# Decayed linear attention with group norm, then expert-choice mixture of experts

A Trainium2 kernel in raw Bass, and a series of changes to it. Each change is traced through the code, then its result is given.

The attention block pipelines 32 items: in trip b the engines project item b + 1, form scores and chunk states for item b, and project and group-normalize item b - 1 and add its residual. Each trip has sixteen jobs, four in each of four 128-token chunks; the tensor engine fills PSUM banks, the vector engine masks scores into `s_sb` and builds the decayed `state` tensors, the scalar engine evacuates banks, and the gpsimd engine forms norm factors and values. Counting semaphores such as `s_ready`, `av_done`, `kv_read`, `st_ready` and `y_ready` order the engines, with fixed increments per item. Softmaxed gate scores are transposed into `rows`, sixteen rounds of top-eight pick 128 tokens per item and expert in each of two groups of items, and the expert block gathers those tokens, runs the split-precision MLP and scatter-adds the result.

## The inputs

The reference program's inputs, by name, type and shape:

~~~text
L0_attn_x: float32 [32, 512, 256]
L0_attn_Wq: float32 [256, 256]
L0_attn_bq: float32 [256]
L0_attn_Wk: float32 [256, 256]
L0_attn_bk: float32 [256]
L0_attn_Wv: float32 [256, 256]
L0_attn_bv: float32 [256]
L0_attn_Wo: float32 [256, 256]
L0_attn_bo: float32 [256]
L0_attn_gamma: float32 [256]
L0_attn_beta: float32 [256]
L0_ffn_gate_w: float32 [256, 8]
L0_ffn_w1: float32 [8, 256, 1024]
L0_ffn_w2: float32 [8, 1024, 256]
~~~

## The kernel

This version passes the check below. Parts that the changes do not touch are left out, as marked.

~~~python
from contextlib import ExitStack
import concourse.bass as bass
from concourse import mybir
F32 = mybir.dt.float32
F32R = mybir.dt.float32r
I32 = mybir.dt.int32
U32 = mybir.dt.uint32
ALU = mybir.AluOpType
ACT = mybir.ActivationFunctionType
AX = mybir.AxisListType
P = 128
B, S, D = 32, 512, 256
HEADS, HD = 16, 16
E, FF = 8, 1024
CAP = 2 * S // E
DH = D // P
TT = S // P
FT = FF // P
PAIRS = P // (2 * HD)
DECAY = 0.95
EPS = 1e-5
MAGIC = 1597463007.0
NEWTON = 3
JOBS = TT * PAIRS
SUM_AT = (2, 2, 10)
STATE_AT = (2, 3, 10)
STATS_AT = 3
MOMENTS_AT, MEANS_AT = 4, 5
ROUND_AT = 11
ROWS_AT = 9
RS = 2 + 4 * NEWTON
LS = RS + 2
GRP = 4
NG = B // GRP
BE = B * E
C_ID, C_MASK, C_G, C_BD, C_QD, C_PAR, C_PPAR, C_KD, C_OFF, C_N = \
    0, 128, 256, 384, 512, 640, 642, 644, 645, 647
V_BQ, V_BK, V_BO, V_GA, V_BE, V_N = 0, 2, 4, 6, 8, 10
def wait_apart(eng, sem, value, passed):
    eng.wait_ge(sem, value)
    if not isinstance(value, int):
        eng.sem_inc(passed, 1)
def rsqrt_steps(eng, var, ve, r, a, chain, base, passed):
    k = 0
    def step(ins):
        nonlocal k
        k += 1
        ins.then_inc(chain, 1)
        wait_apart(eng, chain, base + k, passed)
    step(eng.tensor_scalar(ve, var, EPS, None, ALU.add))
    step(eng.tensor_scalar(r.bitcast(I32), ve.bitcast(I32), -0.5, MAGIC, ALU.mult, ALU.add))
    for _ in range(NEWTON):
# ... lines 53 to 56 left out
class Routing:
    GB = P // E
    ROUNDS = CAP // 8
    LOG2E = 1.4426950408889634
    LN2_HI, LN2_LO = 0.693359375, -2.12194440054690581e-4
    ROUND = 12582912.0
    COEF = [1 / 5040, 1 / 720, 1 / 120, 1 / 24, 1 / 6, 0.5, 1.0, 1.0]
    STEPS = 19
    ODD = 10
    LAST_PASS_ROUNDS = 4
    STEP_ROUNDS = 4
    LAST_STEP = (ROUNDS - LAST_PASS_ROUNDS) // STEP_ROUNDS
    def __init__(self, ctx, nc, cst):
        def sb(name, shape, dt=F32):
            return ctx.enter_context(nc.sbuf_tensor(name, shape, dt))
        def sem(name):
            return ctx.enter_context(nc.semaphore(name))
        self.cst = cst
        self.score = sb("gate_scores", [P, TT, BE])
        self.t, self.q, self.n, self.r, self.pw = (sb(f"softmax_{n}", [P, TT, 2 * E]) for n in "tqnrw")
        self.red = sb("softmax_red", [P, TT, 2])
        self.rows = [sb("rows0", [P, S]), sb("rows1", [P, S])]
        self.best = sb("best", [P, 8])
        self.besti = sb("best_index", [P, 8], U32)
        self.top = sb("top", [P, CAP])
        self.topi = sb("topi", [P, CAP], U32)
        self.topf = sb("topf", [P, CAP])
        self.pT = sb("top_p", [P, BE])
        self.idxT = sb("top_idx", [P, BE], U32)
        self.soft = sem("softmax_step")
        self.rows_mm = sem("rows_mm")
        self.rows_ready = sem("rows_ready")
        self.max_ready = sem("max_ready")
        self.index_ready = sem("index_ready")
        self.replaced = sem("replaced")
        self.kept = sem("kept")
        self.top_float = sem("top_float")
        self.top_ready = sem("top_ready")
        self.top_mm = sem("top_mm")
        self.chosen = sem("chosen")
    def softmax_step(self, dve, pair, k, scored):
        def experts(ap):
            return ap.rearrange("p t (b e) -> p t b e", e=E)
# ... lines 100 to 103 left out
        if k == 0:
            wait_apart(dve, scored, 2 * TT * pair + 2 * TT, self.passed)
        else:
            dve.wait_ge(self.soft, self.STEPS * pair + k)
        if k == 0:
# ... lines 109 to 111 left out
        elif k == 2:
            ins = dve.tensor_scalar(t, t, -87.0, None, ALU.max)
        elif k == 3:
            ins = dve.tensor_scalar(n, t, self.LOG2E, self.ROUND, ALU.mult, ALU.add)
        elif k == 4:
            ins = dve.tensor_scalar(n, n, self.ROUND, None, ALU.subtract)
        elif k == 5:
            ins = dve.scalar_tensor_tensor(r, n, -self.LN2_HI, t, ALU.mult, ALU.add)
        elif k == 6:
            ins = dve.scalar_tensor_tensor(r, n, -self.LN2_LO, r, ALU.mult, ALU.add)
        elif k == 7:
            ins = dve.tensor_scalar(q, r, self.COEF[0], None, ALU.mult)
        elif k < 14:
            ins = dve.scalar_tensor_tensor(q, q, self.COEF[k - 7], r, ALU.add, ALU.mult)
# ... lines 126 to 135 left out
        ins.then_inc(self.soft, 1)
    def turn_rows(self, pe, g, bank):
        pe.wait_ge(self.soft, self.STEPS * self.GB // 2 * (g + 1))
        for t in range(TT):
            last = pe.transpose(bank[:, t * P:(t + 1) * P], self.score[:, t, g * P:(g + 1) * P],
                                self.cst[:, C_ID:C_ID + P])
        last.then_inc(self.rows_mm, 1)
    def take_rows(self, dve, g, bank):
        dve.wait_ge(self.rows_mm, g + 1)
        dve.tensor_copy(self.rows[0][:], bank[:]).then_inc(self.rows_ready, 1)
    def top_eight(self, dve, g, k, par):
        wait_apart(dve, self.rows_ready, g + 1, self.passed)
        wait_apart(dve, self.replaced, self.ROUNDS * g + k, self.passed)
        wait_apart(dve, self.kept, 2 * (self.ROUNDS * g + k), self.passed)
        dve.max(self.best[:], self.rows[par][:]).then_inc(self.max_ready, 1)
    def their_index(self, dve, g, k, par):
        wait_apart(dve, self.max_ready, self.ROUNDS * g + k + 1, self.passed)
        dve.max_index(self.besti[:], self.best[:], self.rows[par][:]).then_inc(self.index_ready, 1)
    def strike(self, dve, g, k, par):
        dve.match_replace(self.rows[1 - par][:], self.best[:], self.rows[par][:],
                          -1.0).then_inc(self.replaced, 1)
        col = bass.ds(8 * k, 8)
        if g:
            dve.wait_ge(self.top_mm, g)
        dve.tensor_copy(self.top[:, col], self.best[:]).then_inc(self.kept, 1)
        wait_apart(dve, self.index_ready, self.ROUNDS * g + k + 1, self.passed)
        dve.tensor_copy(self.topi[:, col], self.besti[:]).then_inc(self.kept, 1)
    def whole_round(self, dve, g, k):
        self.top_eight(dve, g, k, k % 2)
        self.their_index(dve, g, k, k % 2)
        self.strike(dve, g, k, k % 2)
    def as_float(self, dve, g):
        dve.wait_ge(self.kept, 2 * self.ROUNDS * (g + 1))
        dve.tensor_copy(self.topf[:], self.topi[:]).then_inc(self.top_float, 1)
        dve.wait_ge(self.top_float, g + 1)
        dve.tensor_scalar(self.topf[:], self.topf[:], self.cst[:, C_OFF + g:C_OFF + g + 1], None,
                          ALU.add).then_inc(self.top_ready, 1)
    def turn_top(self, pe, g, bank):
        pe.wait_ge(self.top_ready, g + 1)
        ident = self.cst[:, C_ID:C_ID + P]
        pe.transpose(bank[:, 0:P], self.top[:], ident)
        pe.transpose(bank[:, P:2 * P], self.topf[:], ident).then_inc(self.top_mm, 1)
    def take_top(self, dve, g, bank):
        dve.wait_ge(self.top_mm, g + 1)
        dve.tensor_copy(self.pT[:, g * P:(g + 1) * P], bank[:, 0:P]).then_inc(self.chosen, 1)
        dve.tensor_copy(self.idxT[:, g * P:(g + 1) * P], bank[:, P:2 * P]).then_inc(self.chosen, 1)
def attention_block(nc, x, xn_d, out, wq, wk, wv, wo, gw, w1, bvr, cst_d, vec_d, cst, vec,
                    route, s1, w_in, res, out_stored):
    with ExitStack() as ctx:
        def sb(name, shape, dt=F32):
            return ctx.enter_context(nc.sbuf_tensor(name, shape, dt))
        def ps(name):
            return ctx.enter_context(nc.psum_tensor(name, [P, 512], F32))
        def sem(name):
            return ctx.enter_context(nc.semaphore(name))
        VG = D + 2 * E
        wst = s1[:].rearrange("p h (i n) -> p (h i) n", n=D).rearrange("p (i h) n -> p i h n", h=DH)
        gst_w = sb("gate_stage", [P, DH, E])
        bv = sb("bv_rows", [P, D])
        w_hi = [sb(f"w_hi{i}", [P, DH, D], F32R) for i in range(4)]
        w_lo = [sb(f"w_lo{i}", [P, DH, D], F32R) for i in range(4)]
        vg_hi = sb("vg_hi", [P, DH, VG], F32R)
        xb = [sb(f"x{i}", [P, TT, D]) for i in range(2)]
        xn = sb("xn", [P, TT, D])
        vraw = sb("v_unbiased", [P, 2, VG])
        st = sb("ln_stats", [P, TT, 6])
        mv = sb("ln_mv", [P, TT, 2])
        ln_ve, ln_r, ln_a, ln_m = (sb(f"ln_{n}", [P, TT]) for n in ("ve", "r", "a", "m"))
        x_hi = sb("x_hi", [P, DH, S], F32R)
        x_lo = sb("x_lo", [P, DH, S], F32R)
        q32 = sb("q32", [P, DH, S])
        k32 = sb("k32", [P, DH, S])
        q_hi = [sb(f"q_hi{i}", [P, DH, 2, S], F32R) for i in range(2)]
        q_lo = [sb(f"q_lo{i}", [P, DH, 2, S], F32R) for i in range(2)]
        k_hi = [sb(f"k_hi{i}", [P, DH, 2, S], F32R) for i in range(2)]
        k_lo = [sb(f"k_lo{i}", [P, DH, 2, S], F32R) for i in range(2)]
        qd = [sb(f"q_decayed{i}", [P, DH, S]) for i in range(2)]
        kn = [sb(f"k_natural{i}", [P, TT - 1, D]) for i in range(2)]
        v = [sb(f"v{i}", [P, TT, D]) for i in range(2)]
        vm = [sb(f"v_parity{i}", [P, TT, 2, D]) for i in range(2)]
        s_sb = [sb(f"s_sb{i}", [P, DH, 2, P]) for i in range(4)]
        kvt = sb("kv_masked", [P, DH, P])
        state = [sb(f"state{i}", [P, DH, P]) for i in range(TT - 1)]
        a_hi = sb("a_hi", [P, DH, S], F32R)
        a_lo = sb("a_lo", [P, DH, S], F32R)
        o32 = sb("o32", [P, DH, S])
        ost = sb("o_stats", [P, DH, 6])
        gm = sb("g_moments", [P, DH, 2])
        gs = sb("g_means", [P, DH, 2])
        gn_ve, gn_r, gn_a, gn_m, gn_s, gn_b = (sb(f"gn_{n}", [P, DH]) for n in ("ve", "r", "a", "m", "s", "b"))
        yT = sb("yT", [P, DH, S])
        fb = [ps("front0"), ps("front1")]
        sbk = [ps("scores0"), ps("scores1")]
        cb = [ps("misc0"), ps("misc1")]
        ob = [ps("attn0"), ps("attn1")]
        pool_passed = sem("pool_passed")
        dve_passed = sem("dve_passed")
        route.passed = dve_passed
        consts_in = sem("consts_in")
        w_split = sem("w_split")
        vm_zero = sem("vm_zero")
        x_in = [sem("x_in0"), sem("x_in1")]
        ln_st = sem("ln_st")
# ... lines 239 to 261 left out
        s_ready = sem("s_ready")
        av_done = sem("av_done")
        ahi_ready = sem("ahi_ready")
        alo_ready = sem("alo_ready")
# ... lines 266 to 283 left out
        def parity(p, of=C_PAR):
            return cst[:, of + p:of + p + 1]
        kdec = cst[:, C_KD:C_KD + 1]
        def repeat(ap, n):
            return ap.unsqueeze(1).broadcast_to([P, n, ap.shape[1]])
# ... lines 289 to 291 left out
        def passes(eng, one):
            MID = Routing.GB
# ... lines 294 to 306 left out
        def has(b):
            return not isinstance(b, int) or 0 <= b < B
        def least(value):
            return max(value, 0) if isinstance(value, int) else value
        block = ctx.enter_context(nc.Block())
        @block.sync
        def _(sp):
            sp.dma_start(xb[0][:], x_v[0]).then_inc(x_in[0], 16)
            sp.dma_start(cst[:], cst_d).then_inc(consts_in, 16)
            sp.dma_start(vec[:], vec_d).then_inc(consts_in, 16)
            sp.dma_start(bv[:], bvr).then_inc(consts_in, 16)
# ... lines 318 to 323 left out
            def normed(l, par):
                sp.wait_ge(xn_ready, TT * l + TT)
                sp.dma_start(xn_v[l], xn[:]).then_inc(xn_stored, 16)
                if has(l + 2):
                    sp.dma_start(xb[par][:], x_v[l + 2]).then_inc(x_in[par], 16)
            normed(0, 0)
            def one(b, par):
                if has(b - 2):
                    sp.wait_ge(res_ready, 2 * b - 2)
                    sp.dma_start(out_v[b - 2], res[:]).then_inc(out_stored, 16)
                if has(b - 1):
                    sp.wait_ge(out_stored, least(16 * b - 16))
                    sp.dma_start(res[:], x_v[b - 1]).then_inc(res_in, 16)
                if has(b + 2):
                    normed(b + 2, par)
# ... lines 339 to 343 left out
        def _(pool):
            for i in range(2):
                pool.memset(vm[i][:], 0.0).then_inc(vm_zero, 1)
            def ln_factor(l):
                wait_apart(pool, ln_mv, TT * l + TT, pool_passed)
                pool.tensor_scalar(ln_m[:], mv[:, :, 0], -1.0, None, ALU.mult).then_inc(ln_chain, 1)
                rsqrt_steps(pool, mv[:, :, 1], ln_ve[:], ln_r[:], ln_a[:], ln_chain, LS * l + 1,
                            pool_passed)
# ... lines 352 to 355 left out
            def one(b, par):
                f, fp, a = b + 1, 1 - par, b - 1
                if has(b + 2):
                    ln_factor(b + 2)
                if has(f):
                    for h in range(DH):
                        pool.wait_ge(qk32, 4 * f + h + 1)
                        pool.tensor_tensor(qd[fp][:, h, :].rearrange("p (c i) -> p c i", c=TT),
                                           q32[:, h, :].rearrange("p (c i) -> p c i", c=TT),
                                           repeat(qdec, TT), ALU.mult).then_inc(qd_ready, 1)
                if has(a):
                    pool.wait_ge(gs_ready, a + 1)
                    n = 0
                    def step(ins):
                        nonlocal n
                        n += 1
                        ins.then_inc(gn_ready, 1)
                        wait_apart(pool, gn_ready, 5 * a + n, pool_passed)
                    step(pool.tensor_tensor(gn_m[:], gs[:, :, 0], gs[:, :, 0], ALU.mult))
                    step(pool.tensor_tensor(gn_m[:], gs[:, :, 1], gn_m[:], ALU.subtract))
                    rsqrt_steps(pool, gn_m[:], gn_ve[:], gn_r[:], gn_a[:], gn_chain, RS * a,
                                pool_passed)
                    pool.wait_ge(y_ready, 2 * a)
                    step(pool.tensor_tensor(gn_s[:], gn_r[:], vec[:, V_GA:V_GA + DH], ALU.mult))
                    step(pool.tensor_tensor(gn_m[:], gs[:, :, 0], gn_s[:], ALU.mult))
                    step(pool.tensor_tensor(gn_b[:], vec[:, V_BE:V_BE + DH], gn_m[:], ALU.subtract))
                if has(f):
                    for t in range(TT):
                        wait_apart(pool, v_out, TT * f + t + 1, pool_passed)
                        pool.tensor_tensor(route.score[:, t, bass.ds(f * E, E)], vraw[:, t % 2, D:D + E],
                                           vraw[:, t % 2, D + E:], ALU.add).then_inc(scored, 1)
                        pool.tensor_tensor(v[fp][:, t, :], vraw[:, t % 2, 0:D], bv[:], ALU.add).then_inc(v_ready, 1)
                        wait_apart(pool, v_ready, TT * f + t + 1, pool_passed)
                        for o in range(2):
                            pool.tensor_copy(
                                vm[fp][:, t, o, :].rearrange("p (r a d) -> p r a d", a=2, d=HD)[:, :, o, :],
                                v[fp][:, t, :].rearrange("p (r a d) -> p r a d", a=2, d=HD)[:, :, o, :]
                            ).then_inc(vm_ready, 1)
            passes(pool, one)
        @block.scalar
        def _(act):
            act.wait_ge(consts_in, 16 * 8)
            for i in range(4):
                act.activation((vg_hi[:, :, 0:D] if i == 2 else w_hi[i][:]), wst[:, i], ACT.Copy).then_inc(w_split, 1)
            act.activation(vg_hi[:, :, D:D + E], gst_w[:], ACT.Copy).then_inc(w_split, 1)
            def norm(l, par, t):
                if t == 0:
                    act.wait_ge(ln_chain, LS * l + LS)
                    act.wait_ge(xn_stored, 16 * l)
                    act.wait_ge(xnt_ready, 2 * l)
                act.activation(xn[:, t, :], xb[par][:, t, :], ACT.Identity, scale=ln_r[:, t:t + 1],
                               bias=ln_m[:, t:t + 1]).then_inc(xn_ready, 1)
            for t in range(TT):
                norm(0, 0, t)
            def one(b, par):
                f, fp, a = b + 1, 1 - par, b - 1
                if has(a):
                    act.wait_ge(av_done, TT * a + TT)
                    for h in range(DH):
                        act.activation(a_hi[:, h, :], ob[h][:], ACT.Copy).then_inc(ahi_ready, 1)
                if has(f):
                    for h in range(DH):
                        act.wait_ge(xnt_ready, 2 * f + h + 1)
                        act.activation(x_hi[:, h, :], fb[h][:], ACT.Copy).then_inc(xhi_ready, 1)
                if has(a):
                    for h in range(DH):
                        act.wait_ge(wo_mm, 2 * a + h + 1)
                        act.activation(o32[:, h, :], fb[h][:], ACT.Identity,
                                       bias=vec[:, V_BO + h:V_BO + h + 1]).then_inc(o_ready, 1)
                if has(f):
                    for j in range(4):
                        h = j % 2
                        src, hi, bias, of = ((q32, q_hi, V_BQ, C_PAR), (k32, k_hi, V_BK, C_PPAR))[j // 2]
                        act.wait_ge(qk_mm, 4 * f + j + 1)
                        act.activation(src[:, h, :], fb[h][:], ACT.Identity,
                                       bias=vec[:, bias + h:bias + h + 1]).then_inc(qk32, 1)
                        act.wait_ge(qk32, 4 * f + j + 1)
                        act.activation(hi[fp][:, h, 0, :], src[:, h, :], ACT.Copy, scale=parity(0, of))
                        act.activation(hi[fp][:, h, 1, :], src[:, h, :], ACT.Copy,
                                       scale=parity(1, of)).then_inc(qk_hi, 1)
                for t in range(TT):
                    if has(f):
                        act.wait_ge(v_mm, TT * f + t + 1)
                        act.wait_ge(v_ready, least(TT * f + t - 1))
                        act.activation(vraw[:, t % 2, :], fb[t % 2][:, 0:VG], ACT.Copy).then_inc(v_out, 1)
                    if has(b + 2):
                        norm(b + 2, par, t)
                    if t == 2 and has(a):
                        act.wait_ge(gn_ready, 5 * a + 5)
                        act.wait_ge(yt_mm, 2 * a)
                        for h in range(DH):
                            act.activation(yT[:, h, :], o32[:, h, :], ACT.Identity, scale=gn_s[:, h:h + 1],
                                           bias=gn_b[:, h:h + 1]).then_inc(y_ready, 1)
                if has(f):
                    act.wait_ge(kt_ready, 2 * f + 1)
                    act.activation(kn[fp][:, 0:2, :], fb[0][:].rearrange("p (c d) -> p c d", c=2), ACT.Copy,
                                   scale=kdec).then_inc(kn_ready, 1)
                    act.wait_ge(kt_ready, 2 * f + 2)
                    act.activation(kn[fp][:, 2, :], fb[1][:, 0:D], ACT.Copy, scale=kdec).then_inc(kn_ready, 1)
            passes(act, one)
        @block.vector
        def _(dve):
            def stats(l, k, par):
                dve.wait_ge(x_in[par], 16 * k + 16)
# ... lines 460 to 462 left out
                for t in range(TT):
                    dve.bn_aggr(mv[:, t, :], st[:, t, :]).then_inc(ln_mv, 1)
            stats(0, 0, 0)
            dve.wait_ge(consts_in, 16 * 8)
            dve.wait_ge(w_split, 5)
            for i in range(4):
                hi = vg_hi[:, :, 0:D] if i == 2 else w_hi[i][:]
                dve.tensor_tensor(w_lo[i][:], wst[:, i], hi.bitcast(F32), ALU.subtract).then_inc(w_split, 1)
            dve.tensor_tensor(vg_hi[:, :, D + E:], gst_w[:], vg_hi[:, :, D:D + E].bitcast(F32),
                              ALU.subtract).then_inc(w_split, 1)
            def state_step(b, c):
                dve.wait_ge(kv_ready, 3 * b + c + 1)
                dst = state[0] if c == 0 else kvt
                dve.tensor_tensor(dst[:], cb[c % 2][:, 0:D].rearrange("p (h d) -> p h d", h=DH),
                                  repeat(bdm, DH), ALU.mult).then_inc(kv_read, 1)
                dve.wait_ge(kv_read, 3 * b + c + 1)
                if c:
                    dve.scalar_tensor_tensor(state[c][:], state[c - 1][:], DECAY ** P, kvt[:],
                                             ALU.mult, ALU.add).then_inc(st_ready, 1)
                    dve.wait_ge(st_ready, 2 * b + c)
            def masked(b, n):
                dve.wait_ge(s_mm, 16 * b + n + 1)
                dve.wait_ge(av_done, TT * b + n // PAIRS)
                dve.tensor_tensor(s_sb[n % 4][:].rearrange("p h a i -> p (h a) i"),
                                  sbk[n % 2][:].rearrange("p (g i) -> p g i", g=4),
                                  repeat(mask, 4), ALU.mult).then_inc(s_ready, 1)
            def a_split(a, h):
                dve.wait_ge(ahi_ready, 2 * a + h + 1)
                dve.tensor_tensor(a_lo[:, h, :], ob[h][:], a_hi[:, h, :].bitcast(F32),
                                  ALU.subtract).then_inc(alo_ready, 1)
            def x_split(f, h):
                dve.wait_ge(xhi_ready, 2 * f + h + 1)
                dve.tensor_tensor(x_lo[:, h, :], fb[h][:], x_hi[:, h, :].bitcast(F32),
                                  ALU.subtract).then_inc(xlo_ready, 1)
            def qk_split(f, fp, j):
                h = j % 2
# ... lines 499 to 504 left out
            def group_moments(a):
                for h in range(DH):
                    dve.wait_ge(o_ready, 2 * a + h + 1)
                    dve.bn_stats(ost[:, h, :], o32[:, h, :]).then_inc(ost_ready, 1)
                wait_apart(dve, ost_ready, 2 * a + 2, dve_passed)
                for h in range(DH):
# ... lines 511 to 515 left out
            def residual(a, j):
                dve.wait_ge(res_in, 16 * a + 16)
                dve.wait_ge(yt_mm, 2 * a + j + 1)
                r = res[:, 2 * j:2 * j + 2, :]
                dve.tensor_tensor(r, fb[j][:].rearrange("p (t c) -> p t c", t=2), r,
                                  ALU.add).then_inc(res_ready, 1)
            def one(b, par, k, group=None):
                f, fp, a = b + 1, 1 - par, b - 1
                for n in range(JOBS):
                    if has(b):
                        if n in STATE_AT:
                            state_step(b, STATE_AT.index(n))
                        masked(b, n)
                    if n == 0 and has(a):
                        a_split(a, 0)
                        a_split(a, 1)
                    if n in (1, 2) and has(f):
                        x_split(f, n - 1)
                    if n == STATS_AT and has(b + 2):
                        stats(b + 2, k + 1, par)
                    if n == MOMENTS_AT and has(a):
                        group_moments(a)
                    if n == MEANS_AT + 1 and has(a):
                        dve.wait_ge(gst_mm, a + 1)
                        dve.tensor_copy(gs[:].rearrange("p h s -> p (h s)"), cb[1][:, 0:2 * DH]).then_inc(gs_ready, 1)
                    if 0 <= n - 6 < 4 and has(f):
                        qk_split(f, fp, n - 6)
                    if par and has(b):
                        if n >= JOBS - Routing.ODD:
                            route.softmax_step(dve, k, n - (JOBS - Routing.ODD), scored)
                    elif not par and has(b - 1):
                        if n < Routing.STEPS - Routing.ODD:
                            route.softmax_step(dve, k - 1, n + Routing.ODD, scored)
                    if group == 0:
                        if n == ROWS_AT and isinstance(b, int) and b == MID:
                            route.take_rows(dve, 0, cb[0])
                        if n == ROUND_AT:
                            route.top_eight(dve, 0, b - MID, par)
                        if n == ROUND_AT + 1:
                            route.their_index(dve, 0, b - MID, par)
                        if n == ROUND_AT + 2:
                            route.strike(dve, 0, b - MID, par)
                    if group == 1:
                        if n == 0:
                            route.as_float(dve, 0)
                        if n == 2:
                            route.take_top(dve, 0, sbk[1])
                        if n == ROWS_AT + 1:
                            route.take_rows(dve, 1, sbk[0])
                            for r in range(Routing.LAST_PASS_ROUNDS // 2):
                                route.whole_round(dve, 1, r)
                    if n in (13, 14) and has(a):
                        residual(a, n - 13)
                    if n == JOBS - 1 and group == 1:
                        for r in range(Routing.LAST_PASS_ROUNDS // 2, Routing.LAST_PASS_ROUNDS):
                            route.whole_round(dve, 1, r)
            MID = Routing.GB
# ... lines 573 to 587 left out
        def _(pe):
            pe.wait_ge(w_split, 10)
            def product(dst, terms):
                for i, (w, m) in enumerate(terms):
                    last = pe.matmul(dst, w, m, start=i == 0, stop=i == len(terms) - 1)
                return last
            def three(hi, lo, mhi, mlo):
                return [(hi, mhi), (hi, mlo), (lo, mhi)]
            def front(b, f, fp, n):
                h = n % 2
                bank = fb[h]
                if n < 2:
                    pe.wait_ge(xn_ready, TT * f + TT)
                    pe.wait_ge(kn_ready, least(2 * b + h + 1))
                    for t in range(TT):
                        last = pe.transpose(bank[:, t * P:(t + 1) * P], xn[:, t, h * P:(h + 1) * P], ident)
                    last.then_inc(xnt_ready, 1)
                elif 4 <= n < 8:
# ... lines 606 to 608 left out
                    if j < 2:
                        pe.wait_ge(o_ready, least(2 * b - 2 + j + 1))
                    else:
                        pe.wait_ge(qk32, 4 * f + j - 1)
# ... lines 613 to 616 left out
                elif 8 <= n < 12:
# ... lines 618 to 623 left out
                    for c in range(DH):
                        pe.matmul(bank[:, 0:VG], x_hi[:, c, toks], vg_hi[:, c, :], start=c == 0, stop=False,
                                  skip_group_check=True)
                        pe.matmul(bank[:, 0:D], x_hi[:, c, toks], w_lo[2][:, c, :], start=False, stop=False,
                                  skip_group_check=True)
                        last = pe.matmul(bank[:, 0:VG], x_lo[:, c, toks], vg_hi[:, c, :], start=False,
                                         stop=c == DH - 1, skip_group_check=True)
                    last.then_inc(v_mm, 1)
                elif n >= 14:
                    j = n - 14
                    pe.wait_ge(v_out, TT * f + j + 3)
                    pe.wait_ge(res_ready, least(2 * b - 2 + j + 1))
                    for c in (0, 1) if j == 0 else (2,):
                        for g in range(DH):
                            last = pe.transpose(bank[:, (c - 2 * j) * D + g * P:(c - 2 * j) * D + (g + 1) * P],
                                                k32[:, g, c * P:(c + 1) * P], ident)
                    last.then_inc(kt_ready, 1)
            def back(b, a, n):
                j = n % 2
                if 2 <= n < 4:
# ... lines 644 to 646 left out
                    elif has(b):
                        pe.wait_ge(kn_ready, 2 * b + j + 1)
                    else:
                        pe.wait_ge(res_ready, 2 * b - 3 + j)
                    cols = slice(j * P, (j + 1) * P)
                    product(fb[j][:], [p for c in range(DH) for p in
                                       three(w_hi[3][:, c, cols], w_lo[3][:, c, cols],
                                             a_hi[:, c, :], a_lo[:, c, :])]).then_inc(wo_mm, 1)
                if n == MEANS_AT:
                    pe.wait_ge(gm_ready, 2 * a + 2)
                    pe.wait_ge(kv_read, min(3 * b + 2, 3 * B) if isinstance(b, int) else 3 * b + 2)
                    pe.matmul(cb[1][:, 0:2 * DH], gones, gm[:].rearrange("p h s -> p (h s)"),
                              start=True, stop=True).then_inc(gst_mm, 1)
                if 12 <= n < 14:
                    pe.wait_ge(y_ready, 2 * a + 2)
                    if has(b + 1):
                        pe.wait_ge(v_out, TT * (b + 1) + j + 3)
                    for t in range(2):
                        for h in range(DH):
                            last = pe.transpose(fb[j][:, t * D + h * P:t * D + (h + 1) * P],
                                                yT[:, h, (2 * j + t) * P:(2 * j + t + 1) * P], ident)
                    last.then_inc(yt_mm, 1)
            def scores(b, par, n):
                c, p = n // PAIRS, n % PAIRS
                pe.wait_ge(s_ready, least(16 * b + n - 1))
                rows = slice(64 * (p // 2), 64 * (p // 2) + 64)
                toks = slice(c * P, (c + 1) * P)
                for h in range(DH):
                    last = product(sbk[n % 2][:, h * 2 * P:(h + 1) * 2 * P],
                                   three(k_hi[par][rows, h, p % 2, toks], k_lo[par][rows, h, p % 2, toks],
                                         q_hi[par][rows, h, :, toks], q_lo[par][rows, h, :, toks]))
                last.then_inc(s_mm, 1)
            def chunk_state(b, par, c):
# ... lines 680 to 684 left out
                elif c == 1:
                    pe.wait_ge(gs_ready, least(b - 1))
                else:
                    pe.wait_ge(kv_read, 3 * b + 1)
                    if isinstance(b, int) and b == Routing.GB:
                        pe.wait_ge(route.rows_ready, 1)
                for h in range(DH):
                    last = pe.matmul(cb[c % 2][:, h * P:(h + 1) * P], kn[par][:, c, h * P:(h + 1) * P],
                                     v[par][:, c, h * P:(h + 1) * P], start=True, stop=True)
                last.then_inc(kv_ready, 1)
            def values(b, par, c):
                toks = slice(c * P, (c + 1) * P)
                if c == 0:
                    pe.wait_ge(alo_ready, 2 * b)
                else:
                    if c == 1:
                        pe.wait_ge(kv_read, 3 * b + 1)
                    else:
                        pe.wait_ge(st_ready, 2 * b + c - 1)
                    for h in range(DH):
                        pe.matmul(ob[h][:, toks], state[c - 1][:, h, :], qd[par][:, h, toks], start=True, stop=False,
                                  skip_group_check=True)
                pe.wait_ge(vm_ready, 2 * TT * b + 2 * c + 2)
                pe.wait_ge(s_ready, 16 * b + PAIRS * (c + 1))
                for h in range(DH):
                    for a in range(2):
                        for p in range(PAIRS):
                            rows = slice(32 * p, 32 * p + 32)
                            last = pe.matmul(ob[h][rows, toks], vm[par][:, c, a, h * P + 32 * p:h * P + 32 * p + 32],
                                             s_sb[p][:, h, a, :], start=(c == 0 and a == 0), stop=a == 1,
                                             skip_group_check=True)
                last.then_inc(av_done, 1)
            def one(b, par):
                f, fp, a = b + 1, 1 - par, b - 1
                if has(b):
                    pe.wait_ge(qk_lo, 4 * b + 4)
                for n in range(JOBS):
                    if has(b):
                        for c in range(TT - 1):
                            if n == SUM_AT[c]:
                                chunk_state(b, par, c)
                        scores(b, par, n)
                    if n == 0 and has(a):
                        values(a, 1 - par, TT - 1)
                    if has(b) and n and n % PAIRS == 0:
                        values(b, par, n // PAIRS - 1)
                    if has(f):
                        front(b, f, fp, n)
                    if has(a):
                        back(b, a, n)
                    if isinstance(b, int) and b == Routing.GB and n == ROWS_AT:
                        pe.wait_ge(kv_read, 3 * b + 1)
                        route.turn_rows(pe, 0, cb[0])
                    if isinstance(b, int) and b == B and n == 1:
                        pe.wait_ge(s_ready, 16 * B)
                        route.turn_top(pe, 0, sbk[1])
                    if isinstance(b, int) and b == B and n == ROWS_AT:
                        route.turn_rows(pe, 1, sbk[0])
            passes(pe, one)
def expert_block(nc, xn_d, out, w1, w2, cst, route, s1, w_in, out_stored):
    with ExitStack() as ctx:
        def sb(name, shape, dt=F32):
            return ctx.enter_context(nc.sbuf_tensor(name, shape, dt))
        def ps(name):
            return ctx.enter_context(nc.psum_tensor(name, [P, 512], F32))
        def sem(name):
            return ctx.enter_context(nc.semaphore(name))
        SL = GRP * CAP
# ... lines 753 to 787 left out
        PIECES = NG
# ... lines 789 to 804 left out
            def load(e):
                sp.dma_start(s1[:], w1_v[e]).then_inc(w_in, 16)
                sp.dma_start(s2[:], w2_v[e]).then_inc(w_in, 16)
            sp.dma_start(s2[:], w2_v[0]).then_inc(w_in, 16)
            def one(e, par, first, last):
                if not last:
                    if first:
                        sp.wait_ge(first_lo, 4)
                    else:
                        sp.wait_ge(w_lo, PIECES * e)
                    load(e + 1)
            experts(sp, one)
        @block.gpsimd
        def _(pool):
            W = DH * FF // PIECES
            def split(e, par, j):
# ... lines 821 to 823 left out
                for s_, hi, lo in flat:
                    last = pool.tensor_copy(hi[:, bass.ds(j * W, W)], s_[:, bass.ds(j * W, W)])
                last.then_inc(w_hi, 1)
                wait_apart(pool, w_hi, PIECES * e - PIECES + j + 1, passed)
                for s_, hi, lo in flat:
                    last = pool.tensor_tensor(lo[:, bass.ds(j * W, W)], s_[:, bass.ds(j * W, W)],
                                              hi[:, bass.ds(j * W, W)].bitcast(F32), ALU.subtract)
                last.then_inc(w_lo, 1)
            def take(dst, ready, e, g, n):
                pool.tensor_copy(dst[:].rearrange("p (b o) -> p b o", o=1),
                                 idx_v[:, bass.ds(g * GRP, GRP), bass.ds(e, 1)]).then_inc(ready, 1)
                wait_apart(pool, ready, n + 1, passed)
# ... lines 836 to 842 left out
            def scatter(e, g, n):
# ... lines 844 to 846 left out
                for k in range(GRP):
                    pool.indirect_dma_start(out_rows, bass.IndirectOffsetOnAxis(sidx[:, k:k + 1], 0), y[:, k, :],
                                            None, compute_op=ALU.add).then_inc(scattered, 16)
            gather(0, 0, 0)
            def one(e, par, first, last):
                n0 = NG * e
                gather(e, 1, n0 + 1)
                if first:
                    pool.wait_ge(out_stored, 16 * B)
                else:
                    scatter(e - 1, NG - 1, n0 - 1)
                if not last:
                    wait_apart(pool, w_in, 32 * e + 64, passed)
                    wait_apart(pool, y_mm, GRP * NG * e, passed)
                    split(e + 1, 1 - par, 0)
                if first:
                    for g in range(1, NG // 2 - 1):
                        gather(e, g + 1, g + 1)
                        scatter(e, g - 1, g - 1)
                        split(e + 1, 1 - par, g)
                    pool.wait_ge(route.chosen, 4)
                with pool.Fori(NG // 2 - 1 if first else 1, NG - 1) as g:
                    gather(e, g + 1, n0 + g + 1)
                    scatter(e, g - 1, n0 + g - 1)
                    if not last:
                        split(e + 1, 1 - par, g)
                if not last:
                    gather(e + 1, 0, n0 + NG)
                scatter(e, NG - 2, n0 + NG - 2)
                if not last:
                    split(e + 1, 1 - par, NG - 1)
# ... lines 878 to 889 left out
            def transposed(n):
                for h in range(DH):
                    act.wait_ge(xt_mm, 2 * n + h + 1)
                    act.activation(xt_hi[:, h, :], tb[h][:], ACT.Copy).then_inc(xth, 1)
# ... lines 894 to 904 left out
            def one(e, par, first, last):
                n0 = NG * e
                transposed(n0)
                if not first:
                    weighted(e - 1, NG - 1, n0 - 1)
                hidden(n0)
                with act.Fori(1, NG) as g:
                    transposed(n0 + g)
                    weighted(e, g - 1, n0 + g - 1)
                    hidden(n0 + g)
                if last:
                    weighted(e, NG - 1, n0 + NG - 1)
# ... lines 917 to 985 left out
            def one(e, par, first, last):
                n0 = NG * e
                transposes(n0)
                if first:
                    pe.wait_ge(first_lo, 2)
                    up(par, n0)
                    pe.wait_ge(first_lo, 4)
                    for n in range(1, NG // 2):
                        transposes(n)
                        down(par, n - 1)
                        if n == Routing.LAST_STEP:
                            pe.wait_ge(xtl, 2 * n + 2)
                            route.turn_top(pe, 1, tb[0])
                        up(par, n)
                else:
                    down(1 - par, n0 - 1)
                    pe.wait_ge(w_lo, PIECES * e)
                    up(par, n0)
                with pe.Fori(NG // 2 if first else 1, NG) as g:
                    transposes(n0 + g)
                    down(par, n0 + g - 1)
                    up(par, n0 + g)
                if last:
                    down(par, n0 + NG - 1)
            experts(pe, one)
def build(nc, x, wq, wk, wv, wo, gw, w1, w2, bvr, cst_d, vec_d, out):
    xn_d = nc.dram_tensor("xn_rows", [B * S, D], F32).ap()
    with ExitStack() as ctx:
        cst = ctx.enter_context(nc.sbuf_tensor("cst", [P, C_N], F32))
        vec = ctx.enter_context(nc.sbuf_tensor("vec", [P, V_N], F32))
        route = Routing(ctx, nc, cst)
        s1 = ctx.enter_context(nc.sbuf_tensor("w1_stage", [P, DH, FF], F32))
        w_in = ctx.enter_context(nc.semaphore("w_in"))
        res = ctx.enter_context(nc.sbuf_tensor("res", [P, TT, D], F32))
        out_stored = ctx.enter_context(nc.semaphore("out_stored"))
# ... lines 1021 to 1041 left out
def kernel(L0_attn_x, L0_attn_Wq, L0_attn_bq, L0_attn_Wk, L0_attn_bk, L0_attn_Wv, L0_attn_bv, L0_attn_Wo,
# ... lines 1043 to 1046 left out
    def cols(a):
        return np.asarray(a).reshape(DH, P).T
# ... lines 1049 to 1056 left out
    args = [nc.dram_tensor(n, list(a.shape), F32, kind="ExternalInput").ap() for n, a in arrays.items()]
    out = nc.dram_tensor("out", [B, S, D], F32, kind="ExternalOutput").ap()
# ... lines 1059 to 1062 left out
~~~

## The check

Each version is built for the chip and then run in the instruction-level simulator with its race detector on. The run must end, and the outputs must be finite and agree with the reference within bounds. A version can fail by a data race (a PSUM bank conflict among them), a semaphore race, a deadlock, NaN or inf, wrong values, a read of memory that it has not written, or a refusal by the build. The simulator fills memory that was never written with NaN and refuses most reads of bytes that still belong to an earlier tile.

## Change 1, to the kernel above

~~~diff
--- before.py
+++ after.py
@@ -472,12 +472,11 @@
                               ALU.subtract).then_inc(w_split, 1)
             def state_step(b, c):
                 dve.wait_ge(kv_ready, 3 * b + c + 1)
-                dst = state[0] if c == 0 else kvt
-                dve.tensor_tensor(dst[:], cb[c % 2][:, 0:D].rearrange("p (h d) -> p h d", h=DH),
+                dve.tensor_tensor(state[c][:], cb[c % 2][:, 0:D].rearrange("p (h d) -> p h d", h=DH),
                                   repeat(bdm, DH), ALU.mult).then_inc(kv_read, 1)
                 dve.wait_ge(kv_read, 3 * b + c + 1)
                 if c:
-                    dve.scalar_tensor_tensor(state[c][:], state[c - 1][:], DECAY ** P, kvt[:],
+                    dve.scalar_tensor_tensor(state[c][:], state[c - 1][:], DECAY ** P, state[c][:],
                                              ALU.mult, ALU.add).then_inc(st_ready, 1)
                     dve.wait_ge(st_ready, 2 * b + c)
             def masked(b, n):
~~~

The change drops `kvt` as the target of the masked product in `state_step`: every chunk writes `state[c]` directly, and the decayed sum is then formed in place. Two things are to be checked: whether every `values` read of the old `state[c]` is finished before the masked product is written there, and whether each reader of `state[c]` for c above 0 waits for the decayed sum.

Each call of `values(b, par, c)` with c of 1, 2 or 3 reads `state[c - 1]` on the tensor engine, and every call ends in one `av_done` increment, four per item. On the vector queue `masked(b, 0)` precedes the first `state_step` (n = 2) and waits with `dve.wait_ge(av_done, TT * b + n // PAIRS)`, which is 4b. That count includes chunk 3 of item b - 1, and the Trainium skill's TensorE page has matmuls complete in program order. All old reads are therefore over before any product lands in `state`.

The product increments only `kv_read`; the sum increments `st_ready`, twice per item. `values` waits for `st_ready` 2b + 1 before reading `state[1]` and 2b + 2 before `state[2]`, while item b - 1 leaves the count at 2b, so a bare product satisfies neither. The sum follows `dve.wait_ge(kv_read, 3 * b + c + 1)` and reads and writes the same elements. The c = 2 sum reads `state[1]` behind the wait for 2b + 1. Both places hold.

Verdict: it passes the check.

Result: the version passed the check.

## Change 2, on top of change 1

~~~diff
--- before.py
+++ after.py
@@ -80,7 +80,7 @@
         self.besti = sb("best_index", [P, 8], U32)
         self.top = sb("top", [P, CAP])
         self.topi = sb("topi", [P, CAP], U32)
-        self.topf = sb("topf", [P, CAP])
+        self.topf = self.rows[1][:, 0:CAP]
         self.pT = sb("top_p", [P, BE])
         self.idxT = sb("top_idx", [P, BE], U32)
         self.soft = sem("softmax_step")
@@ -166,15 +166,15 @@
         self.strike(dve, g, k, k % 2)
     def as_float(self, dve, g):
         dve.wait_ge(self.kept, 2 * self.ROUNDS * (g + 1))
-        dve.tensor_copy(self.topf[:], self.topi[:]).then_inc(self.top_float, 1)
+        dve.tensor_copy(self.topf, self.topi[:]).then_inc(self.top_float, 1)
         dve.wait_ge(self.top_float, g + 1)
-        dve.tensor_scalar(self.topf[:], self.topf[:], self.cst[:, C_OFF + g:C_OFF + g + 1], None,
+        dve.tensor_scalar(self.topf, self.topf, self.cst[:, C_OFF + g:C_OFF + g + 1], None,
                           ALU.add).then_inc(self.top_ready, 1)
     def turn_top(self, pe, g, bank):
         pe.wait_ge(self.top_ready, g + 1)
         ident = self.cst[:, C_ID:C_ID + P]
         pe.transpose(bank[:, 0:P], self.top[:], ident)
-        pe.transpose(bank[:, P:2 * P], self.topf[:], ident).then_inc(self.top_mm, 1)
+        pe.transpose(bank[:, P:2 * P], self.topf, ident).then_inc(self.top_mm, 1)
     def take_top(self, dve, g, bank):
         dve.wait_ge(self.top_mm, g + 1)
         dve.tensor_copy(self.pT[:, g * P:(g + 1) * P], bank[:, 0:P]).then_inc(self.chosen, 1)
@@ -192,7 +192,7 @@
         wst = s1[:].rearrange("p h (i n) -> p (h i) n", n=D).rearrange("p (i h) n -> p i h n", h=DH)
         gst_w = sb("gate_stage", [P, DH, E])
         bv = sb("bv_rows", [P, D])
-        w_hi = [sb(f"w_hi{i}", [P, DH, D], F32R) for i in range(4)]
+        w_hi = [None if i == 2 else sb(f"w_hi{i}", [P, DH, D], F32R) for i in range(4)]
         w_lo = [sb(f"w_lo{i}", [P, DH, D], F32R) for i in range(4)]
         vg_hi = sb("vg_hi", [P, DH, VG], F32R)
         xb = [sb(f"x{i}", [P, TT, D]) for i in range(2)]
@@ -213,8 +213,7 @@
         kn = [sb(f"k_natural{i}", [P, TT - 1, D]) for i in range(2)]
         v = [sb(f"v{i}", [P, TT, D]) for i in range(2)]
         vm = [sb(f"v_parity{i}", [P, TT, 2, D]) for i in range(2)]
-        s_sb = [sb(f"s_sb{i}", [P, DH, 2, P]) for i in range(4)]
-        kvt = sb("kv_masked", [P, DH, P])
+        s_sb = [sb(f"s_sb{i}", [P, DH, 2, P]) for i in range(2 * PAIRS)]
         state = [sb(f"state{i}", [P, DH, P]) for i in range(TT - 1)]
         a_hi = sb("a_hi", [P, DH, S], F32R)
         a_lo = sb("a_lo", [P, DH, S], F32R)
@@ -223,7 +222,6 @@
         gm = sb("g_moments", [P, DH, 2])
         gs = sb("g_means", [P, DH, 2])
         gn_ve, gn_r, gn_a, gn_m, gn_s, gn_b = (sb(f"gn_{n}", [P, DH]) for n in ("ve", "r", "a", "m", "s", "b"))
-        yT = sb("yT", [P, DH, S])
         fb = [ps("front0"), ps("front1")]
         sbk = [ps("scores0"), ps("scores1")]
         cb = [ps("misc0"), ps("misc1")]
@@ -418,6 +416,7 @@
                         act.wait_ge(xnt_ready, 2 * f + h + 1)
                         act.activation(x_hi[:, h, :], fb[h][:], ACT.Copy).then_inc(xhi_ready, 1)
                 if has(a):
+                    act.wait_ge(yt_mm, 2 * a)
                     for h in range(DH):
                         act.wait_ge(wo_mm, 2 * a + h + 1)
                         act.activation(o32[:, h, :], fb[h][:], ACT.Identity,
@@ -442,9 +441,8 @@
                         norm(b + 2, par, t)
                     if t == 2 and has(a):
                         act.wait_ge(gn_ready, 5 * a + 5)
-                        act.wait_ge(yt_mm, 2 * a)
                         for h in range(DH):
-                            act.activation(yT[:, h, :], o32[:, h, :], ACT.Identity, scale=gn_s[:, h:h + 1],
+                            act.activation(o32[:, h, :], o32[:, h, :], ACT.Identity, scale=gn_s[:, h:h + 1],
                                            bias=gn_b[:, h:h + 1]).then_inc(y_ready, 1)
                 if has(f):
                     act.wait_ge(kt_ready, 2 * f + 1)
@@ -481,8 +479,8 @@
                     dve.wait_ge(st_ready, 2 * b + c)
             def masked(b, n):
                 dve.wait_ge(s_mm, 16 * b + n + 1)
-                dve.wait_ge(av_done, TT * b + n // PAIRS)
-                dve.tensor_tensor(s_sb[n % 4][:].rearrange("p h a i -> p (h a) i"),
+                dve.wait_ge(av_done, least(TT * b + n // PAIRS - 1))
+                dve.tensor_tensor(s_sb[n % (2 * PAIRS)][:].rearrange("p h a i -> p (h a) i"),
                                   sbk[n % 2][:].rearrange("p (g i) -> p g i", g=4),
                                   repeat(mask, 4), ALU.mult).then_inc(s_ready, 1)
             def a_split(a, h):
@@ -663,7 +661,7 @@
                     for t in range(2):
                         for h in range(DH):
                             last = pe.transpose(fb[j][:, t * D + h * P:t * D + (h + 1) * P],
-                                                yT[:, h, (2 * j + t) * P:(2 * j + t + 1) * P], ident)
+                                                o32[:, h, (2 * j + t) * P:(2 * j + t + 1) * P], ident)
                     last.then_inc(yt_mm, 1)
             def scores(b, par, n):
                 c, p = n // PAIRS, n % PAIRS
@@ -710,7 +708,7 @@
                         for p in range(PAIRS):
                             rows = slice(32 * p, 32 * p + 32)
                             last = pe.matmul(ob[h][rows, toks], vm[par][:, c, a, h * P + 32 * p:h * P + 32 * p + 32],
-                                             s_sb[p][:, h, a, :], start=(c == 0 and a == 0), stop=a == 1,
+                                             s_sb[PAIRS * (c % 2) + p][:, h, a, :], start=(c == 0 and a == 0), stop=a == 1,
                                              skip_group_check=True)
                 last.then_inc(av_done, 1)
             def one(b, par):
~~~

The change places `topf` in `rows[1]`, normalizes `o32` in place of `yT`, drops the `w_hi` entry at index 2, and doubles `s_sb` to eight buffers with a looser `av_done` wait. Two things are to be checked: whether that wait covers the last `values` read of each reused `s_sb` buffer, and whether `rows[1]` and `topf` are never live at the same time.

Job n = 4c + p writes `s_sb[n % (2 * PAIRS)]`, index 4(c % 2) + p, the index `values` reads. The old contents belong to the chunk two earlier, whose `values` call brings `av_done` to 4b + c - 1, exactly the count in `least(TT * b + n // PAIRS - 1)`. `state` stays covered: `state[0]` and `state[1]` are rewritten after the wait for 4b - 1, `state[2]` at n = 10 after waits for 4b.

Round 15 reads `rows[1]` and writes `rows[0]`; `as_float` waits for `kept` 32(g + 1), and the vector queue is FIFO, so those reads precede `topf`. Group 1's first strike rewrites `rows[1]` at n = 10, behind `take_top` at n = 2, which waits for the transpose of `topf` through `top_mm`.

The in-place `o32` write follows `gn_ready` 5a + 5, hence `bn_stats`; the refill waits for `yt_mm` 2a, the previous item's transposes. Index 2 of `w_hi` is served by `vg_hi`. The printed tensors total 207.5 KiB per partition, within the roughly 208 KiB on the Trainium skill's SBUF page.

Verdict: it passes the check.

Result: the version passed the check.

## Change 3, on top of change 2

~~~diff
--- before.py
+++ after.py
@@ -479,8 +479,8 @@
                     dve.wait_ge(st_ready, 2 * b + c)
             def masked(b, n):
                 dve.wait_ge(s_mm, 16 * b + n + 1)
-                dve.wait_ge(av_done, least(TT * b + n // PAIRS - 1))
-                dve.tensor_tensor(s_sb[n % (2 * PAIRS)][:].rearrange("p h a i -> p (h a) i"),
+                dve.wait_ge(av_done, TT * b + n // PAIRS)
+                dve.tensor_tensor(s_sb[n % 4][:].rearrange("p h a i -> p (h a) i"),
                                   sbk[n % 2][:].rearrange("p (g i) -> p g i", g=4),
                                   repeat(mask, 4), ALU.mult).then_inc(s_ready, 1)
             def a_split(a, h):
~~~

The change makes `masked` write `s_sb[n % 4]` and wait for `av_done` at `TT * b + n // PAIRS`, leaving the eight-buffer list and the indexing in `values` as they are. Two things are to be checked: whether `values` reads, for every chunk, the `s_sb` buffers that `masked` wrote for it, and whether the `av_done` wait protects each buffer from being overwritten early.

`masked` writes `s_sb[n % 4]`, so the sixteen jobs of an item fill only indices 0 to 3, once per chunk. `values` reads `s_sb[PAIRS * (c % 2) + p]`: chunks 0 and 2 use indices 0 to 3, chunks 1 and 3 use 4 to 7. In item 0 the tensor engine calls `values` with c = 1 at n = 8. Its wait `pe.wait_ge(s_ready, 16 * b + PAIRS * (c + 1))` asks for 8, which jobs 0 to 7 supply whichever buffers they wrote. The first score matmul (h = 0, a = 0, p = 0) then takes `s_sb[4]`, which has received no score.

Job 4c + p overwrites index p, last filled for chunk c - 1, and `values` for chunk c - 1 brings `av_done` to 4b + c, the count now awaited. That wait guards indices 0 to 3, but chunk 1's scores sit there unread. The program therefore reads never-written memory at the first odd chunk. A chip would multiply stale SBUF bytes there, so the result would be wrong on it too.

Verdict: it reads memory that it has not written, or goes out of bounds.

Result: the version read memory that it had not written, or went out of bounds.

~~~text
RuntimeError: Attempt to read data for sbuf tensor s_sb4 (id: 69) accessed memory that's uninitialized
~~~

## Change 4, to the kernel above

~~~diff
--- before.py
+++ after.py
@@ -442,9 +442,8 @@
                         norm(b + 2, par, t)
                     if t == 2 and has(a):
                         act.wait_ge(gn_ready, 5 * a + 5)
-                        act.wait_ge(yt_mm, 2 * a)
                         for h in range(DH):
-                            act.activation(yT[:, h, :], o32[:, h, :], ACT.Identity, scale=gn_s[:, h:h + 1],
+                            act.activation(o32[:, h, :], o32[:, h, :], ACT.Identity, scale=gn_s[:, h:h + 1],
                                            bias=gn_b[:, h:h + 1]).then_inc(y_ready, 1)
                 if has(f):
                     act.wait_ge(kt_ready, 2 * f + 1)
~~~

The change makes the scalar engine write the group-normalized result back into `o32` instead of `yT`, and removes the `yt_mm` wait in front of it. Two things are to be checked: whether the buffer that `back` transposes for `yt_mm` is the one that holds the normalized result, and whether every reader of the earlier `o32` contents has finished before the in-place write.

`back` transposes `yT[:, h, (2 * j + t) * P:(2 * j + t + 1) * P]` into `fb[j]` at n = 12 and 13, behind `pe.wait_ge(y_ready, 2 * a + 2)`. The scalar engine now puts the normalized result into `o32` and still increments `y_ready` once per h. In trip b = 1, with a = 0, the two in-place writes raise `y_ready` to 2 and open that wait, although the only activation that filled `yT` now targets `o32`. At n = 12, j = 0, the four transposes of 128 columns cover all 512 columns of `fb[0]`, the bank `front0`, with the NaN fill of unwritten memory.

The earlier contents of `o32` are read by `bn_stats`. The vector engine waits for `ost_ready` 2a + 2, later raises `gs_ready`, the gpsimd engine waits for `gs_ready` a + 1, and its five steps bring `gn_ready` to 5a + 5, which the in-place write awaits. That place holds, and losing the `yt_mm` wait harms nothing while the transposes do not read `o32`. `residual` adds the bank to `res`, so the NaN would reach the output.

Verdict: it produces NaN or inf.

Result: the version produced NaN or inf.

~~~text
NonfiniteError: front0 has 65536 nan elements, 100%
~~~
